# A change to a kernel

A Trainium2 kernel in raw Bass. Each change is traced through the code before it is run; then its result is given, and at the end why.

## The inputs

From the reference program:

~~~python
kernel_name = 'mk_conv_preact_d2_conv_nhwc1024_r4_2fc4df'
~~~

The reference program's inputs, by name, type and shape:

~~~text
x: float32 [4, 16, 16, 256]
L0_conv_w_in: float32 [8, 16]
L0_conv_w_qk: float32 [256, 128]
L0_conv_w_out: float32 [16, 8]
L0_conv_rel_bias: float32 [32, 8]
L1_conv_w_qkv: float32 [768, 256]
L1_conv_w_out: float32 [256, 256]
~~~

## The kernel

This version passes the check below. Parts that the changes do not touch are left out, as marked.

~~~python
import math
from contextlib import ExitStack
import numpy as np
import concourse.bass as bass
from concourse import mybir
F32 = mybir.dt.float32
F32R = mybir.dt.float32r
ALU = mybir.AluOpType
ACT = mybir.ActivationFunctionType
AX = mybir.AxisListType
P = 128
BATCH, HEIGHT, WIDTH, CH = 4, 16, 16, 256
TOK = HEIGHT * WIDTH
TT = TOK // P
CT = CH // P
HD = 16
HA = 8
HB = 16
CHUNK = 4 * WIDTH
NCH = TOK // CHUNK
GRP = 32
# ... lines 22 to 27 stand in the diff
BLK = 8
# ... lines 29 to 44 stand in the diff
    n = np.abs(rel)
    large = exact + (np.log(np.maximum(n, 1).astype(np.float32) / np.float32(exact))
                     / np.float32(math.log(MAXDIST / exact)) * np.float32(half - exact)).astype(np.int32)
    bucket = (rel >= 0) * half + np.where(n < exact, n, np.minimum(large, half - 1))
    return c, (np.arange(NBUCKET)[:, None] == bucket[None, :]).astype(np.float32)
def build(nc, x, w_in, w_qk, w_outa, rel_bias, w_qkv, w_outb, consts, buckets, out):
    with ExitStack() as ctx:
        def sb(name, shape, dt=F32):
            return ctx.enter_context(nc.sbuf_tensor(name, shape, dt))
        def sem(name):
            return ctx.enter_context(nc.semaphore(name))
        X = sb("X", [P, BATCH, TT, CH])
        Xn = sb("Xn", [P, BATCH, TT, CH])
        X1 = sb("X1", [P, BATCH, TT, CH])
        Xc, Sq = X1, Xn
        Part = sb("Part", [P, 2, BATCH, TT, GRP])
        Mu = sb("Mu", [P, BATCH, GRP])
# ... lines 62 to 75 stand in the diff
        woutas = sb("woutas", [HEIGHT, HA, HD])
        wqk = sb("wqk", [P, 2, P])
        WinK = sb("WinK", [P, TT, P])
        WoutK = sb("WoutK", [P, TT, P])
        WQ = sb("WQ", [P, 2, P])
# ... lines 81 to 83 left out
        XR = sb("XR", [P, CH])
        QH = sb("QH", [P, 2, CH], F32R)
        Qst = sb("Qst", [P, 3, 2, CH], F32R)
        KH = sb("KH", [P, 3, 2, CH], F32R)
# ... lines 88 to 99 left out
        gnb = sb("gnb", [P, CT])
        KORDER = (0, 0, 1, 2, 3, 2, 1)
# ... lines 102 to 112 stand in the diff
        hot, diag = PT[0:NBUCKET, 4, :], PT[0:HA, 5, :]
        NM = sb("NM", [P, 2, 32])
# ... lines 115 to 118 left out
        ON = sb("ON", [P, 2, 2, P])
        OT = sb("OT", [P, 2, 2, P])
        Y = sb("Y", [P, 2, CH])
        bank = [ctx.enter_context(nc.psum_tensor(f"bank{n}", [P, BW], F32)) for n in range(8)]
        S_BANK, Z_BANK, O_BANK, F_BANK, G_BANK = 0, 2, 4, 6, 7
        rows = nc.dram_tensor("bias_rows", (HA, NDIAG), F32, kind="Internal").ap()
# ... lines 125 to 131 stand in the diff
        spread_ready = sem("spread_ready")
        small_done, small_ready = sem("small_done"), sem("small_ready")
# ... lines 134 to 140 stand in the diff
        xn_dve, xn_pool = sem("xn_dve"), sem("xn_pool")
        xr_done, xr_ready = sem("xr_done"), sem("xr_ready")
        q_done, k_done, v_done = sem("q_done"), sem("k_done"), sem("v_done")
        qh_ready, kh_ready, q_ready, k_ready, v_ready = (sem(n) for n in ("qh_ready", "kh_ready", "q_ready", "k_ready", "v_ready"))
        vx_ready = sem("vx_ready")
        xt_done, gm_done, gv_done, xt_ready = sem("xt_done"), sem("gm_done"), sem("gv_done"), sem("xt_ready")
        agg_ready, mom_ready, gve_ready, grs_ready, gnb_ready = (sem(n) for n in ("agg_ready", "mom_ready", "gve_ready", "grs_ready", "gnb_ready"))
# ... lines 148 to 153 stand in the diff
        block = ctx.enter_context(nc.Block())
        def is_a(i):
            return i < BATCH
        def halves(i):
            return i + 1 if is_a(i) else BATCH + 2 * (i - BATCH + 1)
        def grouped(t, b):
            return t[:, b].rearrange("p t (g c) -> p t g c", c=GC)
        def spread(t, b):
            return t[:, b].unsqueeze(1).unsqueeze(3).to_broadcast([P, TT, GRP, GC])
# ... lines 163 to 169 stand in the diff
            sp.dma_start(rb[:], rel_bias).then_inc(rb_in, 16)
            sp.dma_start(hot, buckets).then_inc(hot_in, 16)
            for b in range(1, BATCH):
                sp.dma_start(X[:, b], x[b].rearrange("(t p) c -> p t c", p=P)).then_inc(x_in[b], 16)
# ... lines 174 to 180 stand in the diff
                for cp in range(2):
                    n = halves(i - 1) + cp + 1
                    sp.wait_ge(res_ready, n)
                    sp.dma_start(out[i - BATCH, cp * P:(cp + 1) * P, :], Y[:, cp]).then_inc(y_out[cp], 16)
            for half in range(2):
# ... lines 186 to 213 stand in the diff
                nc.gpsimd.memset(VB[0:CHUNK, n, 0, :, HD:], 1.0).then_inc(fills, 1)
                pool.wait_ge(fills, 4 + 3 * n)
# ... lines 216 to 230 stand in the diff
                else:
                    pool.wait_ge(fills, 11)
# ... lines 233 to 254 left out
                        window_values(i - BATCH)
# ... lines 256 to 291 stand in the diff
                        pe.wait_ge(small_ready, 2)
                    else:
                        pe.wait_ge(xn_pool, i)
                    wait_bank_f(i)
                    for t in range(TT):
                        last = nc.tensor.matmul(f[:, 0:CH], WinK[:, t, :], Xn[:, i, t, :], start=(t == 0), stop=(t == TT - 1))
                    last.then_inc(xr_done, 1)
# ... lines 299 to 315 stand in the diff
                                                    start=(t == 0), stop=(t == TT - 1))
                    last.then_inc(v_done, 1)
            def project_b(i, step):
# ... lines 319 to 328 left out
                if step == 1:
                    pe.wait_ge(agg_ready, b + 1)
# ... lines 331 to 337 stand in the diff
                    nc.tensor.matmul(m[:, 4:4 + CT], con[:, C_GRP:C_GRP + P], mom[:], start=True, stop=True).then_inc(gv_done, 1)
                if step in (3, 4):
                    if step == 3:
# ... lines 341 to 343 left out
                    for g in range(2):
                        for k in range(CT):
                            col = (step - 3) * CH + g * P
# ... lines 347 to 349 left out
                if step == 5:
                    pe.wait_ge(kh_ready, i + 1)
                    for t in range(TT):
                        for k in range(CT):
                            last = nc.tensor.matmul(f[:, t * CH:(t + 1) * CH], XT[:, k, t * P:(t + 1) * P], WT[:, k, 2 * CH:],
                                                    start=(k == 0), stop=(k == CT - 1))
                    last.then_inc(v_done, 1)
# ... lines 357 to 419 stand in the diff
                    pe.wait_ge(q_ready, i + 1)
                    if is_a(i):
                        pe.wait_ge(k_ready, i + 1)
# ... lines 423 to 425 left out
            def shifted(i, u):
                idx = i * BLK + u
# ... lines 428 to 433 left out
            def values(i, half):
                o = bank[O_BANK + half]
                pe.wait_ge(p_ready, i * BLK + 4 * (half + 1))
                if half == 0:
                    if is_a(i):
                        pe.wait_ge(v_ready, v_total(i))
                        if i == 0:
                            pe.wait_ge(fills, 1)
                    else:
# ... lines 443 to 448 stand in the diff
                    else:
                        pe.wait_ge(ot_ready, halves(i - 1))
                if is_a(i):
# ... lines 452 to 458 stand in the diff
                        for c2 in range(2):
                            for hh in range(4):
                                h = 4 * j + hh
# ... lines 462 to 468 stand in the diff
                n = halves(i - 1) + (half if not is_a(i) else 0) if i else 0
                o = bank[O_BANK + half]
                if step == 0:
                    if is_a(i):
                        pe.wait_ge(os_ready, 2 * (i + 1))
                        for nt in range(2):
                            for q in range(2):
                                col = (2 * nt + q) * P
# ... lines 477 to 482 left out
                if step == 1:
                    pe.wait_ge(on_ready, n + 1)
                    t2 = bank[O_BANK + 1] if is_a(i) else o
                    for k in range(2):
                        src = ON[:, k, 0, :] if is_a(i) else ON[:, half, k, :]
                        last = nc.tensor.transpose(t2[:, k * P:(k + 1) * P], src, ident)
                    last.then_inc(t2_done, 1)
                if step == 2:
                    pe.wait_ge(ot_ready, n + 1)
                    if is_a(i):
                        for t in range(TT):
                            last = nc.tensor.matmul(o[:, t * CH:(t + 1) * CH], WoutK[:, t, :],
                                                    OT[:, 0, :, :].rearrange("p a b -> p (a b)"), start=True, stop=True)
                    else:
# ... lines 497 to 530 stand in the diff
                        if u == 0:
# ... lines 532 to 549 left out
        def _(dve):
            V = nc.vector
            V.memset(avg[:], 1.0 / (TOK * GC)).then_inc(dve_fills, 1)
            V.memset(eps[:], EPS).then_inc(dve_fills, 1)
            def part_sums(g, src, which, done):
                b0, b1 = GROUPS[g]
                V.tensor_reduce(Part[:, which, b0:b1].rearrange("p b t g -> p (b t g)"),
# ... lines 557 to 563 stand in the diff
                    part_sums(g, X, 0, part_ready)
                if step == 1:
                    dve.wait_ge(mean_done, g + 1)
                    if g == 0:
                        mean = m[:, 0:GRP].unsqueeze(1).unsqueeze(3).to_broadcast([P, TT, GRP, GC])
                        V.tensor_tensor(grouped(Xc, 0), grouped(X, 0), mean, op=ALU.subtract).then_inc(cent_ready, 1)
                    else:
                        V.tensor_copy(Mu[:, b0:b1].rearrange("p b g -> p (b g)"), m[:, 0:(b1 - b0) * GRP]).then_inc(mu_ready, 1)
                if step == 2:
                    dve.wait_ge(sq_ready, b1)
                    part_sums(g, Sq, 1, part2_ready)
                if step == 3:
                    dve.wait_ge(sd_ready, g + 1)
# ... lines 577 to 583 stand in the diff
                sub = con[:, C_SUB:C_SUB + HD]
                small = bank[Z_BANK]
                V.tensor_tensor(WinK[:].rearrange("p t (h f) -> p (t h) f", f=HD),
                                small[:, 0:TT * HA].unsqueeze(2).to_broadcast([P, TT * HA, HD]),
                                sub.unsqueeze(1).to_broadcast([P, TT * HA, HD]), op=ALU.mult).then_inc(small_ready, 1)
# ... lines 589 to 602 stand in the diff
                        dve.wait_ge(qh_ready, i + 1)
                        V.scalar_tensor_tensor(Qst[:, i % 3].rearrange("p t n -> p (t n)"),
                                               QH[:].rearrange("p t n -> p (t n)").bitcast(F32), con[:, C_LOW:C_LOW + 1], f[:],
                                               ALU.mult, ALU.add).then_inc(q_ready, 1)
                    else:
                        dve.wait_ge(kh_ready, i + 1)
                        V.tensor_tensor(KL[:, i % 3].rearrange("p t n -> p (t n)"), f[:],
                                        KH[:, i % 3].rearrange("p t n -> p (t n)").bitcast(F32), op=ALU.subtract).then_inc(k_ready, 1)
                else:
                    b = i - BATCH
                    if which == 0:
# ... lines 614 to 632 stand in the diff
                        dve.wait_ge(pv_done, 2 * (i - 2))
                    V.tensor_copy(VA[:, i % 3, :, :, 0:HD], f[:, 0:2 * P].rearrange("p (m h d) -> p m h d", m=2, d=HD)).then_inc(v_ready, 1)
                else:
                    b = i - BATCH
                    if b == 0:
                        dve.wait_ge(fills, 11)
                    if b >= 3:
                        dve.wait_ge(pv_done, 2 * (i - 2))
                        dve.wait_ge(vx_ready, 3 * (b - 2))
                    for t in range(TT):
                        V.tensor_copy(VB[:, b % 3, 2 * t + 1, :, 0:HD],
                                      f[:, t * CH:(t + 1) * CH].rearrange("p (h d) -> p h d", d=HD)).then_inc(v_ready, 1)
# ... lines 645 to 673 left out
            def block_max(i, u):
                dve.wait_ge(s_done, i * BLK + u + 1)
                s = bank[S_BANK + u % 2]
# ... lines 677 to 683 stand in the diff
                idx = i * BLK + u
                n = 2 if is_a(i) else 4
                dve.wait_ge(max_ready, idx + 1)
                if idx >= DRING:
                    dve.wait_ge(z_done, idx - DRING + 1)
# ... lines 689 to 694 stand in the diff
                dve.wait_ge(t1_done, n + 1)
                V.reciprocal(RC[:, half, :], o[:].rearrange("p (a z) -> p a z", z=32)[:, :, HD]).then_inc(rc_ready, 1)
# ... lines 697 to 706 left out
            def residual(i, half):
# ... lines 708 to 713 left out
                else:
                    b = i - BATCH
                    if b:
# ... lines 717 to 747 stand in the diff
                                residual(i - 2, 0)
# ... lines 749 to 764 left out
                    if BATCH <= i + 1 < UNITS:
# ... lines 766 to 768 left out
                            queries_keys(i + 1, 0)
# ... lines 770 to 805 stand in the diff
                        if i:
                            act.wait_ge(k_done, i)
                        A.activation(XR[:], f[:, 0:CH], ACT.Copy).then_inc(xr_ready, 1)
# ... lines 809 to 818 left out
                else:
# ... lines 820 to 831 left out
                    if which == 2:
# ... lines 833 to 835 left out
                        src = f[:].rearrange("p (g n) -> p g n", g=2)
                        for slot, c, m in ((0, 0, 1), (1, 0, 4), (5, 2, 1), (6, 1, 1)):
                            last = A.activation(Kf[:, b % 3, :, slot * CHUNK:(slot + m) * CHUNK],
# ... lines 839 to 845 stand in the diff
            def unnormalised(i, half):
# ... lines 847 to 851 left out
            def normalised(i, half):
                n = (halves(i - 1) if i else 0) + (0 if is_a(i) else half)
                t2 = bank[O_BANK + 1] if is_a(i) else bank[O_BANK + half]
                act.wait_ge(t2_done, n + 1)
# ... lines 856 to 874 stand in the diff
                        if u == 0:
# ... lines 876 to 891 left out
    consts, buckets = shape_constants()
# ... lines 893 to 903 left out
~~~

## The check

Each version is built for the chip and then run in the instruction-level simulator with its race detector on. The run must end, and the outputs must be finite and agree with the reference within bounds. A version can fail by a data race, a semaphore race, a deadlock, NaN or inf, wrong values, a read of memory that it has not written, or a refusal by the build. The simulator fills memory that was never written with NaN and refuses most reads of bytes that still belong to an earlier tile. The race detector takes semaphore waits and drains, with what follows from them, as order. Queue order serves between TensorE's matmuls and transposes, except in the row-tile case below; on another engine it does not order a compute instruction's write after an earlier compute instruction's read, whatever the distance. It also counts as data races, when nothing orders them, two engines on one PSUM bank and 32-partition quadrant, reads included; two matmuls from different row tiles of one tiling mode into one bank and quadrant; and two Pool instructions in which different Q7 cores both read or both write the same 16 partitions, the cores being counted from each operand's start partition. A wait on an engine's compute instruction covers its earlier compute instructions. Most reads of SBUF or PSUM bytes last written under another tensor's name are refused, padding included.

## Change 1, to the kernel above

~~~diff
--- before.py
+++ after.py
@@ -22,6 +22,7 @@
 GC = CH // GRP
 EPS = 1e-5
 SCALE = HD ** -0.5
+LOWEST = float(np.finfo(np.float32).min)
 NBUCKET = 32
 MAXDIST = 32
 UNITS = 2 * BATCH
@@ -29,16 +30,17 @@
 BW = 512
 TOEP = CH + P
 NDIAG = 512
-C_ID, C_REV, C_GRP, C_SUB, C_HEAD, C_LOW = 0, P, 2 * P, 3 * P, 3 * P + HD, 3 * P + HD + 8
+C_ID, C_GRP, C_SUB, C_HEAD, C_QUAD, C_HALF, C_LOW = 0, P, 2 * P, 2 * P + HD, 2 * P + HD + 8, 2 * P + HD + 12, 2 * P + HD + 14
 C_END = C_LOW + 1
 def shape_constants():
     p = np.arange(P)
     c = np.zeros((P, C_END), np.float32)
     c[p, C_ID + p] = 1
-    c[p, C_REV + P - 1 - p] = 1
     c[:, C_GRP:C_GRP + P] = (p[:, None] // GC == p[None, :] // GC) / GC
     c[p, C_SUB + p % HD] = 1
     c[p, C_HEAD + p // HD] = 1
+    c[p, C_QUAD + p // HD % 4] = 1
+    c[p, C_HALF + p // HD // 4] = 1
     c[:, C_LOW] = -(p // HD % 2)
     rel = 255 - np.arange(NDIAG)
     half, exact = NBUCKET // 2, NBUCKET // 4
@@ -62,14 +64,14 @@
         Sd = sb("Sd", [P, BATCH, GRP])
         Rs = sb("Rs", [P, BATCH, GRP])
         eps = sb("eps", [P, 1])
+        warm = sb("warm", [P, 2])
         avg = sb("avg", [P, P])
         con = sb("con", [P, C_END])
         minus = sb("minus", [P, P], F32R)
-        revr = sb("revr", [P, P], F32R)
         rb = sb("rb", [NBUCKET, HA])
-        Km = sb("Km", [P, 2, 8, TOK], F32R)
-        Uh = sb("Uh", [P, HA, TOEP], F32R)
-        Ul = sb("Ul", [P, HA, TOEP], F32R)
+        Km = sb("Km", [P, 2, 4, TOK], F32R)
+        Tk = sb("Tk", [P, HA, TOEP])
+        Tq = sb("Tq", [P, HA, TOEP])
         win = sb("win", [HA, HEIGHT])
         wouta = sb("wouta", [HEIGHT, HA])
         wins = sb("wins", [HA, HEIGHT, WIDTH])
@@ -102,11 +104,10 @@
         WINDOW = (0, 1, 5, 3)
         Kf = sb("Kf", [P, 3, 2, len(KORDER) * CHUNK])
         Qn = sb("Qn", [P, 3, 2, TOK])
-        Qs = sb("Qs", [P, 2, 2, 2, 3, CHUNK], F32R)
+        Qs = sb("Qs", [P, 2, 2, NCH, 2, CHUNK], F32R)
         QRING = 3
         Qk = sb("Qk", [P, QRING, BW])
         VB = sb("VB", [P, 3, NCH, HB, 32])
-        U = VB[:, 1:3].rearrange("p a b c n -> p (a b c n)")[:, 0:HA * TOEP].rearrange("p (h n) -> p h n", h=HA)
         PT = sb("PT", [P, BLK, BW])
         wqkv = PT[:, 0:3, :].rearrange("p a (b c) -> p (a b) c", c=CH)
         woutb = PT[:, 3, :].rearrange("p (b c) -> p b c", c=CH)
@@ -125,7 +126,9 @@
         x_in = [sem(f"x_in{b}") for b in range(BATCH)]
         con_in, hot_in, rb_in, win_in, wouta_in = (sem(n) for n in ("con_in", "hot_in", "rb_in", "win_in", "wouta_in"))
         wqk_in, wqkv_in, woutb_in = sem("wqk_in"), sem("wqkv_in"), sem("woutb_in")
-        rows_out, toep_in = sem("rows_out"), sem("toep_in")
+        rows_out = sem("rows_out")
+        TPARTS = 4
+        toep_in = [sem(f"toep_in{n}") for n in range(TPARTS)]
         y_out = [sem(f"y_out{half}") for half in range(2)]
         fills, dve_fills = sem("fills"), sem("dve_fills")
         rounded = sem("rounded")
@@ -134,7 +137,7 @@
         diag_done, diag_ready = sem("diag_done"), sem("diag_ready")
         wqk_done, wqk_ready = sem("wqk_done"), sem("wqk_ready")
         wb_done, wb_ready = sem("wb_done"), sem("wb_ready")
-        uh_ready, ul_ready = sem("uh_ready"), sem("ul_ready")
+        tq_done, tq_ready = sem("tq_done"), sem("tq_ready")
         part_ready, mean_done, mu_ready = sem("part_ready"), sem("mean_done"), sem("mu_ready")
         cent_ready, cent_pool, sq_ready = sem("cent_ready"), sem("cent_pool"), sem("sq_ready")
         part2_ready, var_done, sd_ready, rs_ready = sem("part2_ready"), sem("var_done"), sem("sd_ready"), sem("rs_ready")
@@ -148,6 +151,7 @@
         stat_step, mom_step = sem("stat_step"), sem("mom_step")
         s_done, max_ready, d_ready = sem("s_done"), sem("max_ready"), sem("d_ready")
         km_ready, qk_ready = sem("km_ready"), sem("qk_ready")
+        zb_ready = sem("zb_ready")
         z_done, p_ready, pv_done, os_ready = sem("z_done"), sem("p_ready"), sem("pv_done"), sem("os_ready")
         t1_done, rc_ready, on_ready, t2_done, ot_ready, f_done = (sem(n) for n in ("t1_done", "rc_ready", "on_ready", "t2_done", "ot_ready", "f_done"))
         res_ready = sem("res_ready")
@@ -163,7 +167,8 @@
         def v_total(i):
             return i + 1 if is_a(i) else BATCH + 2 * (i - BATCH + 1)
         AHEAD = 2
-        GROUPS = [(0, 1), (1, BATCH)]
+        GROUPS = [(0, 1), (1, 2), (2, BATCH)]
+        SUM_BANK = [O_BANK + 1, O_BANK, O_BANK + 1]
         @block.sync
         def _(sp):
             sp.dma_start(X[:, 0], x[0].rearrange("(t p) c -> p t c", p=P)).then_inc(x_in[0], 16)
@@ -174,7 +179,9 @@
             sp.wait_ge(diag_ready, 1)
             sp.dma_start(rows, diag).then_inc(rows_out, 16)
             sp.wait_ge(rows_out, 16)
-            sp.dma_start(U, bass.AP(rows.tensor, 0, [[1, P], [NDIAG, HA], [1, TOEP]])).then_inc(toep_in, 16)
+            for n in range(TPARTS):
+                h0, h1 = n * HA // TPARTS, (n + 1) * HA // TPARTS
+                sp.dma_start(Tk[:, h0:h1, :], bass.AP(rows.tensor, h0 * NDIAG, [[1, P], [NDIAG, h1 - h0], [1, TOEP]])).then_inc(toep_in[n], 16)
             sp.dma_start(wqkv, w_qkv.rearrange("(a p) c -> p a c", p=P)).then_inc(wqkv_in, 16)
             sp.dma_start(woutb, w_outb.rearrange("(a p) c -> p a c", p=P)).then_inc(woutb_in, 16)
             for i in range(BATCH, UNITS):
@@ -186,28 +193,20 @@
                 sp.wait_ge(y_out[half], 16 * BATCH)
         @block.gpsimd
         def _(pool):
-            pool.dma_start(con[:], consts).then_inc(con_in, 16)
-            pool.dma_start(win[:], w_in).then_inc(win_in, 16)
-            pool.dma_start(wouta[:], w_outa).then_inc(wouta_in, 16)
-            pool.dma_start(wqk[:], w_qk.rearrange("(a p) c -> p a c", p=P)).then_inc(wqk_in, 16)
             pool.wait_ge(win_in, 16)
             nc.gpsimd.tensor_copy(wins[:], win[:].unsqueeze(2).to_broadcast([HA, HEIGHT, WIDTH])).then_inc(spread_ready, 1)
             pool.wait_ge(wouta_in, 16)
             nc.gpsimd.tensor_copy(woutas[:], wouta[:].unsqueeze(2).to_broadcast([HEIGHT, HA, HD])).then_inc(spread_ready, 1)
             nc.gpsimd.memset(VA[:, :, :, :, HD:], 1.0).then_inc(fills, 1)
             nc.gpsimd.memset(mhalf[:], -0.5).then_inc(fills, 1)
-            pool.wait_ge(mu_ready, 1)
-            for b in range(1, BATCH):
-                nc.gpsimd.tensor_tensor(grouped(Xc, b), grouped(X, b), spread(Mu, b), op=ALU.subtract).then_inc(cent_pool, 1)
-            pool.wait_ge(rs_ready, 2)
-            for b in range(1, BATCH):
-                nc.gpsimd.tensor_tensor(grouped(Xn, b), grouped(Xc, b), spread(Rs, b), op=ALU.mult).then_inc(xn_pool, 1)
-                if b == 1:
-                    for h in range(HA):
-                        pool.wait_ge(uh_ready, h + 1)
-                        nc.gpsimd.tensor_tensor(Ul[:, h], U[:, h], Uh[:, h].bitcast(F32), op=ALU.subtract).then_inc(ul_ready, 1)
+            for g in (1, 2):
+                pool.wait_ge(mu_ready, g)
+                for b in range(*GROUPS[g]):
+                    nc.gpsimd.tensor_tensor(grouped(Xc, b), grouped(X, b), spread(Mu, b), op=ALU.subtract).then_inc(cent_pool, 1)
+                pool.wait_ge(rs_ready, g + 1)
+                for b in range(*GROUPS[g]):
+                    nc.gpsimd.tensor_tensor(grouped(Xn, b)[:, :, ::-1, ::-1], grouped(Xc, b), spread(Rs, b), op=ALU.mult).then_inc(xn_pool, 1)
             for n in range(3):
-                pool.wait_ge(ul_ready, HA)
                 pool.wait_ge(fills, 2 + 3 * n)
                 nc.gpsimd.memset(VB[:, n, 1:, :, HD:], 1.0).then_inc(fills, 1)
                 pool.wait_ge(fills, 3 + 3 * n)
@@ -216,15 +215,16 @@
                 nc.gpsimd.memset(VB[CHUNK:, n, 0], 0.0).then_inc(fills, 1)
             def head_queries(i, u):
                 b, idx = i - BATCH, (i - BATCH) * BLK + u
-                cp, g, quad = u // 4, u // 2 % 2, u % 2
+                c, g = u // 2, u % 2
                 if u == 0:
                     pool.wait_ge(qh_ready, i + 1)
                 if idx >= QRING:
                     pool.wait_ge(z_done, i * BLK + u - QRING + 1)
-                nc.gpsimd.tensor_tensor(Qk[:, idx % QRING, :].rearrange("p (h q) -> p h q", h=4),
-                                        Qn[:, b % 3, g, cp * P:(cp + 1) * P].unsqueeze(1).to_broadcast([P, 4, P]),
-                                        con[:, C_HEAD + 4 * quad:C_HEAD + 4 * quad + 4].unsqueeze(2).to_broadcast([P, 4, P]),
-                                        op=ALU.mult).then_inc(qk_ready, 1)
+                nc.gpsimd.tensor_tensor(
+                    Qk[:, idx % QRING, :].rearrange("p (a v q) -> p v a q", a=4, v=2),
+                    Qn[:, b % 3, g, c * CHUNK:(c + 1) * CHUNK].unsqueeze(1).unsqueeze(1).to_broadcast([P, 2, 4, CHUNK]),
+                    con[:, C_HEAD:C_HEAD + 8].rearrange("p (v a) -> p v a", v=2).unsqueeze(3).to_broadcast([P, 2, 4, CHUNK]),
+                    op=ALU.mult).then_inc(qk_ready, 1)
             def scale_b(b):
                 if b:
                     pool.wait_ge(xt_ready, b)
@@ -256,36 +256,52 @@
         @block.tensor
         def _(pe):
             ident = con[:, C_ID:C_ID + P]
-            pe.wait_ge(con_in, 16)
-            pe.wait_ge(spread_ready, 2)
-            small = bank[Z_BANK]
-            for t in range(TT):
-                lhs = wins[:, t * 8:(t + 1) * 8, :].rearrange("h c f -> h (c f)")
-                nc.tensor.matmul(small[:, t * HA:(t + 1) * HA], lhs, con[0:HA, C_ID:C_ID + HA], start=True, stop=True)
-            lhs = woutas[:].rearrange("c h f -> c (h f)")
-            nc.tensor.matmul(small[:, 64:64 + HEIGHT], lhs, con[0:HEIGHT, C_ID:C_ID + HEIGHT], start=True, stop=True).then_inc(small_done, 1)
-            pe.wait_ge(rb_in, 16)
-            pe.wait_ge(hot_in, 16)
-            nc.tensor.matmul(bank[Z_BANK + 1][0:HA, :], rb[:], hot, start=True, stop=True).then_inc(diag_done, 1)
-            pe.wait_ge(wqk_in, 16)
-            for a in range(2):
-                last = nc.tensor.transpose(bank[O_BANK][:, a * P:(a + 1) * P], wqk[:, a, :], ident)
-            last.then_inc(wqk_done, 1)
+            def small_weights():
+                pe.wait_ge(con_in, 16)
+                pe.wait_ge(spread_ready, 2)
+                small = bank[Z_BANK]
+                for t in range(TT):
+                    lhs = wins[:, t * 8:(t + 1) * 8, :].rearrange("h c f -> h (c f)")
+                    nc.tensor.matmul(small[:, t * HA:(t + 1) * HA], lhs, con[0:HA, C_ID:C_ID + HA], start=True, stop=True)
+                lhs = woutas[:].rearrange("c h f -> c (h f)")
+                nc.tensor.matmul(small[:, 64:64 + HEIGHT], lhs, con[0:HEIGHT, C_ID:C_ID + HEIGHT], start=True, stop=True).then_inc(small_done, 1)
+            def bias_rows():
+                pe.wait_ge(rb_in, 16)
+                pe.wait_ge(hot_in, 16)
+                nc.tensor.matmul(bank[Z_BANK + 1][0:HA, :], rb[:], hot, start=True, stop=True).then_inc(diag_done, 1)
+            def query_key_weights():
+                pe.wait_ge(wqk_in, 16)
+                for a in range(2):
+                    last = nc.tensor.transpose(bank[S_BANK][:, a * P:(a + 1) * P], wqk[:, a, :], ident)
+                last.then_inc(wqk_done, 1)
+            def query_bias(h):
+                if h == 0:
+                    pe.wait_ge(small_ready, 2)
+                    pe.wait_ge(diag_ready, 1)
+                pe.wait_ge(toep_in[h * TPARTS // HA], 16)
+                if h >= 2:
+                    pe.wait_ge(tq_ready, h - 1)
+                for w in range(3):
+                    last = nc.tensor.transpose(bank[Z_BANK + h % 2][:, w * P:(w + 1) * P], Tk[:, h, w * P:(w + 1) * P], ident)
+                last.then_inc(tq_done, 1)
             def moments(g, which, ready, done):
                 b0, b1 = GROUPS[g]
                 pe.wait_ge(ready, g + 1)
-                if g:
+                if g == 2:
                     pe.wait_ge(rs_ready, 1)
                 col = 256 * which
                 for t in range(TT):
-                    last = nc.tensor.matmul(bank[O_BANK + 1][:, col:col + (b1 - b0) * GRP], avg[:],
+                    last = nc.tensor.matmul(bank[SUM_BANK[g]][:, col:col + (b1 - b0) * GRP], avg[:],
                                             Part[:, which, b0:b1, t, :], start=(t == 0), stop=(t == TT - 1))
                 last.then_inc(done, 1)
             def wait_bank_f(i):
                 if i > 0:
-                    pe.wait_ge(v_ready, v_total(i - 1))
+                    if is_a(i - 1):
+                        pe.wait_ge(k_ready, i)
+                    else:
+                        pe.wait_ge(v_ready, v_total(i - 1))
             def project_a(i, step):
-                f = bank[F_BANK]
+                f = bank[G_BANK if step % 2 else F_BANK]
                 if step == 0:
                     if i == 0:
                         pe.wait_ge(xn_dve, 1)
@@ -299,17 +315,18 @@
                 if step == 1:
                     if i == 0:
                         pe.wait_ge(wqk_ready, 2)
+                    else:
+                        pe.wait_ge(v_ready, v_total(i - 1))
                     pe.wait_ge(xr_ready, i + 1)
                     for t in range(2):
-                        last = nc.tensor.matmul(f[:, t * CH:(t + 1) * CH], WQ[:, t, :], XR[:], start=True, stop=True)
+                        last = nc.tensor.matmul(f[:, t * CH:(t + 1) * CH], WQ[:, t, :], XR[:, ::-1], start=True, stop=True)
                     last.then_inc(q_done, 1)
                 if step == 2:
-                    pe.wait_ge(q_ready, i + 1)
                     for t in range(2):
                         last = nc.tensor.matmul(f[:, t * CH:(t + 1) * CH], WK[:, t, :], XR[:], start=True, stop=True)
                     last.then_inc(k_done, 1)
                 if step == 3:
-                    pe.wait_ge(k_ready, i + 1)
+                    pe.wait_ge(q_ready, i + 1)
                     for m in range(2):
                         for t in range(TT):
                             last = nc.tensor.matmul(f[:, m * P:(m + 1) * P], Xn[:, i, t, m * P:(m + 1) * P], WinK[:, t, :],
@@ -331,7 +348,7 @@
                     if b:
                         pe.wait_ge(gve_ready, b)
                     else:
-                        pe.wait_ge(wb_ready, 4)
+                        pe.wait_ge(v_ready, v_total(i - 1))
                     nc.tensor.matmul(m[:, 0:CT], con[:, C_GRP:C_GRP + P], agg[:, :, 0], start=True, stop=True).then_inc(gm_done, 1)
                 if step == 2:
                     pe.wait_ge(mom_ready, b + 1)
@@ -357,63 +374,42 @@
             def scores_a(i, u):
                 s = bank[S_BANK + u % 2]
                 n, q, r = i % 3, u // 4, 32 * (u % 4)
-                if i == 0:
-                    pe.wait_ge(uh_ready, u + 1)
-                for nt in range(2):
-                    for mt in range(2):
-                        col = (nt + 1 - mt) * P
-                        nc.tensor.matmul(s[:, nt * CH + mt * P:nt * CH + (mt + 1) * P], Uh[:, u, col:col + P], revr[:],
-                                         start=(nt + mt == 0), stop=False, skip_group_check=True)
                 for nt in range(2):
                     last = nc.tensor.matmul(s[:, nt * CH:(nt + 1) * CH], Qst[r:r + 32, n, q, nt * P:(nt + 1) * P],
-                                            KH[r:r + 32, n, q, :], start=False, stop=(nt == 1), skip_group_check=True)
+                                            KH[r:r + 32, n, q, :], start=(nt == 0), stop=(nt == 1), skip_group_check=True)
                 return last
             def scores_b(i, u):
-                s = bank[S_BANK + u % 2]
                 b = i - BATCH
-                cp, g, quad = u // 4, u // 2 % 2, u % 2
-                pe.wait_ge(km_ready, 4 * b + u % 4 + 1)
-                for c2 in range(2):
-                    c = 2 * cp + c2
-                    keys = Km[:, g, 4 * quad:4 * quad + 4, :]
-                    if c == 0:
-                        rhs = keys[:, :, 0:CHUNK].unsqueeze(2).to_broadcast([P, 4, 2, CHUNK])
-                    else:
-                        rhs = keys[:, :, (c - 1) * CHUNK:(c + 1) * CHUNK]
-                    pair = Qs[:, b % 2, g, cp].rearrange("p a q -> p (a q)")
-                    last = nc.tensor.matmul(s[:], pair[:, c2 * CHUNK:(c2 + 2) * CHUNK], rhs, start=(c2 == 0), stop=(c2 == 1))
-                return last
+                c, g = u // 2, u % 2
+                if u < 2:
+                    pe.wait_ge(km_ready, 2 * b + g + 1)
+                keys = Km[:, g, :, :]
+                if c == 0:
+                    rhs = keys[:, :, 0:CHUNK].unsqueeze(2).to_broadcast([P, 4, 2, CHUNK])
+                else:
+                    rhs = keys[:, :, (c - 1) * CHUNK:(c + 1) * CHUNK]
+                return nc.tensor.matmul(bank[S_BANK + u % 2][:], Qs[:, b % 2, g, c].rearrange("p v q -> p (v q)"), rhs,
+                                        start=True, stop=True)
             def shifted_a(i, u):
                 z = bank[Z_BANK + u % 2]
                 n, q, r = i % 3, u // 4, 32 * (u % 4)
-                if i == 0:
-                    pe.wait_ge(ul_ready, u + 1)
-                for table in (Uh, Ul):
-                    strip = table[:, u, :]
-                    strip = bass.AP(strip.tensor, strip.offset, [strip.ap[0], [P, 2], [1, CH]])
-                    nc.tensor.matmul(z[:], revr[:], strip, start=(table is Uh), stop=False, skip_group_check=True)
                 zs = z[:].rearrange("p (s n) -> p s n", s=2)
                 nc.tensor.matmul(z[:], minus[:], D[:, (i * BLK + u) % DRING, 0:CH].unsqueeze(1).to_broadcast([P, 2, CH]),
-                                 start=False, stop=False, skip_group_check=True)
+                                 start=True, stop=False, skip_group_check=True)
                 for s in range(2):
-                    mt = 1 - s
                     for keys in (KH, KL):
-                        last = nc.tensor.matmul(zs[:, s, :], keys[r:r + 32, n, q, mt * P:(mt + 1) * P], Qst[r:r + 32, n, q, :],
+                        last = nc.tensor.matmul(zs[:, s, :], keys[r:r + 32, n, q, s * P:(s + 1) * P], Qst[r:r + 32, n, q, :],
                                                 start=False, stop=(s == 1 and keys is KL), skip_group_check=True)
                 return last
             def shifted_b(i, u):
                 z = bank[Z_BANK + u % 2]
                 b = i - BATCH
-                cp, g = u // 4, u // 2 % 2
+                c, g = u // 2, u % 2
                 nc.tensor.matmul(z[:], minus[:], D[:, (i * BLK + u) % DRING, :], start=True, stop=False, skip_group_check=True)
                 pe.wait_ge(qk_ready, b * BLK + u + 1)
-                heads = Qk[:, (b * BLK + u) % QRING, :].rearrange("p (h c q) -> p h c q", h=4, c=2)
-                zs = z[:].rearrange("p (h c q) -> p h c q", h=4, c=2)
-                for c2 in range(2):
-                    w = WINDOW[2 * cp + c2] * CHUNK
-                    last = nc.tensor.matmul(zs[:, :, c2, :], Kf[:, b % 3, g, w:w + 2 * CHUNK], heads[:, :, c2, :],
-                                            start=False, stop=(c2 == 1), skip_group_check=True)
-                return last
+                w = WINDOW[c] * CHUNK
+                return nc.tensor.matmul(z[:], Kf[:, b % 3, g, w:w + 2 * CHUNK], Qk[:, (b * BLK + u) % QRING, :],
+                                        start=False, stop=True, skip_group_check=True)
             def scores(i, u):
                 idx = i * BLK + u
                 if u == 0:
@@ -443,6 +439,7 @@
                         pe.wait_ge(vx_ready, 3 * (i - BATCH + 1))
                     if i == 0:
                         pe.wait_ge(wb_ready, 4)
+                        pe.wait_ge(rs_ready, 3)
                 if i > 0:
                     if half == 0 or not is_a(i - 1):
                         pe.wait_ge(res_ready, halves(i - 1) - (0 if is_a(i - 1) else 1 - half))
@@ -452,7 +449,7 @@
                     for mt in range(2):
                         for hh in range(4):
                             last = nc.tensor.matmul(o[32 * hh:32 * hh + 32, 0:CH], VA[:, i % 3, mt, 4 * half + hh, :],
-                                                    PT[:, 4 * half + hh, (1 - mt) * CH:(2 - mt) * CH],
+                                                    PT[:, 4 * half + hh, mt * CH:(mt + 1) * CH],
                                                     start=(mt == 0), stop=(mt == 1))
                 else:
                     for j in range(4):
@@ -462,7 +459,7 @@
                                 col = j * P + c2 * CHUNK
                                 last = nc.tensor.matmul(o[32 * hh:32 * hh + 32, col:col + CHUNK],
                                                         VB[:, (i - BATCH) % 3, 2 * half + c2, h, :],
-                                                        PT[:, 4 * half + j, hh * P + c2 * CHUNK:hh * P + (c2 + 1) * CHUNK],
+                                                        PT[:, 4 * half + 2 * c2 + j // 2, hh * P + j % 2 * CHUNK:hh * P + (j % 2 + 1) * CHUNK],
                                                         start=True, stop=True)
                 last.then_inc(pv_done, 1)
             def finish(i, half, step):
@@ -497,34 +494,49 @@
                         for g in range(2):
                             last = nc.tensor.matmul(o[:, 0:CH], OT[:, half, g, :], WoT[:, g, :], start=(g == 0), stop=(g == 1))
                     last.then_inc(f_done, 1)
-            def weights_b():
-                pe.wait_ge(wqkv_in, 16)
-                pe.wait_ge(woutb_in, 16)
-                pe.wait_ge(small_ready, 2)
-                pe.wait_ge(diag_ready, 1)
-                pe.wait_ge(wqk_ready, 2)
-                pe.wait_ge(rs_ready, 2)
-                for n in range(4):
-                    for m in range(4):
-                        if n < 3:
-                            src = wqkv[:, 2 * n + m % 2, (m // 2) * P:(m // 2 + 1) * P]
-                        else:
-                            src = woutb[:, m % 2, (m // 2) * P:(m // 2 + 1) * P]
-                        last = nc.tensor.transpose(bank[Z_BANK + n][:, m * P:(m + 1) * P], src, ident)
-                    last.then_inc(wb_done, 1)
+            def weights_b(n):
+                if n == 0:
+                    pe.wait_ge(wqkv_in, 16)
+                    pe.wait_ge(rs_ready, 2)
+                else:
+                    pe.wait_ge(wb_ready, n)
+                if n == 3:
+                    pe.wait_ge(woutb_in, 16)
+                for m in range(4):
+                    if n < 3:
+                        src = wqkv[:, 2 * n + m % 2, (m // 2) * P:(m // 2 + 1) * P]
+                    else:
+                        src = woutb[:, m % 2, (m // 2) * P:(m // 2 + 1) * P]
+                    last = nc.tensor.transpose(bank[O_BANK][:, m * P:(m + 1) * P], src, ident)
+                last.then_inc(wb_done, 1)
             pe.wait_ge(dve_fills, 1)
             moments(0, 0, part_ready, mean_done)
+            bias_rows()
             moments(0, 1, part2_ready, var_done)
-            for step in range(4):
-                project_a(0, step)
+            small_weights()
+            project_a(0, 0)
+            query_key_weights()
             moments(1, 0, part_ready, mean_done)
+            project_a(0, 1)
+            project_a(0, 2)
             moments(1, 1, part2_ready, var_done)
-            weights_b()
-            pe.wait_ge(rounded, 2)
+            project_a(0, 3)
+            query_bias(0)
+            query_bias(1)
+            pe.wait_ge(rounded, 1)
             for i in range(UNITS + 2):
                 for u in range(BLK):
                     if i < UNITS:
                         scores(i, u)
+                    if i == 0:
+                        if u + 2 < HA:
+                            query_bias(u + 2)
+                        if u in (1, 3, 5, 7):
+                            weights_b(u // 2)
+                        if u == 2:
+                            moments(2, 0, part_ready, mean_done)
+                        if u == 5:
+                            moments(2, 1, part2_ready, var_done)
                     if 0 < i <= UNITS:
                         shifted(i - 1, u)
                     if 1 < i <= UNITS + 1:
@@ -557,7 +569,7 @@
                                 src[:, b0:b1].rearrange("p b t (g c) -> p (b t g) c", c=GC), AX.X, ALU.add).then_inc(done, 1)
             def norm_x(g, step):
                 b0, b1 = GROUPS[g]
-                m = bank[O_BANK + 1]
+                m = bank[SUM_BANK[g]]
                 if step == 0:
                     for b in range(b0, b1):
                         dve.wait_ge(x_in[b], 16)
@@ -577,7 +589,7 @@
                     V.reciprocal(Rs[:, b0:b1], Sd[:, b0:b1]).then_inc(rs_ready, 1)
                     if g == 0:
                         dve.wait_ge(rs_ready, 1)
-                        V.tensor_tensor(grouped(Xn, 0), grouped(Xc, 0), spread(Rs, 0), op=ALU.mult).then_inc(xn_dve, 1)
+                        V.tensor_tensor(grouped(Xn, 0)[:, :, ::-1, ::-1], grouped(Xc, 0), spread(Rs, 0), op=ALU.mult).then_inc(xn_dve, 1)
             def small_weights():
                 dve.wait_ge(con_in, 16)
                 dve.wait_ge(small_done, 1)
@@ -589,14 +601,15 @@
                 V.tensor_tensor(WoutK[:].rearrange("p t (c f) -> p (t c) f", f=WIDTH),
                                 small[:, 64:64 + HEIGHT].unsqueeze(2).to_broadcast([P, HEIGHT, WIDTH]),
                                 sub.unsqueeze(1).to_broadcast([P, HEIGHT, WIDTH]), op=ALU.mult).then_inc(small_ready, 1)
+            def query_key_weights():
                 dve.wait_ge(wqk_done, 1)
                 for k, w in enumerate((WQ, WK)):
-                    src = bank[O_BANK][:, 0:2 * P].rearrange("p (h k d) -> p h k d", k=2, d=HD)[:, :, k, :]
+                    src = bank[S_BANK][:, 0:2 * P].rearrange("p (h k d) -> p h k d", k=2, d=HD)[:, :, k, :]
                     V.tensor_copy(w[:].rearrange("p t (h r d) -> p (t h) r d", r=2, d=HD),
                                   src.unsqueeze(2).to_broadcast([P, HA, 2, HD])).then_inc(wqk_ready, 1)
             def queries_keys(i, which):
-                f = bank[F_BANK]
                 if is_a(i):
+                    f = bank[G_BANK if which == 0 else F_BANK]
                     if which == 0:
                         if i >= 3:
                             dve.wait_ge(z_done, BLK * (i - 2))
@@ -614,19 +627,21 @@
                         dve.wait_ge(qh_ready, i + 1)
                         if b >= 2:
                             dve.wait_ge(s_done, BLK * (i - 1))
-                        V.tensor_copy(Qs[:, b % 2, :, :, 0:3:2, :], Qn[:, b % 3].rearrange("p g (a c q) -> p g a c q", a=2, c=2)).then_inc(q_ready, 1)
-            def head_keys(i, part):
+                        for v in range(2):
+                            last = V.tensor_scalar(Qs[:, b % 2, :, :, v, :], Qn[:, b % 3].rearrange("p g (c q) -> p g c q", c=NCH),
+                                                   con[:, C_HALF + v:C_HALF + v + 1], None, ALU.mult)
+                        last.then_inc(q_ready, 1)
+            def head_keys(i, g):
                 b = i - BATCH
-                g, quad = part // 2, part % 2
                 dve.wait_ge(kh_ready, i + 1)
                 if b:
-                    dve.wait_ge(s_done, BLK * (i - 1) + 4 + part + 1)
-                for h in range(4 * quad, 4 * quad + 4):
-                    last = V.tensor_scalar(Km[:, g, h, :], Kf[:, b % 3, g, CHUNK:CHUNK + TOK],
-                                           con[:, C_HEAD + h:C_HEAD + h + 1], None, ALU.mult)
+                    dve.wait_ge(s_done, BLK * (i - 1) + 7 + g)
+                for a in range(4):
+                    last = V.tensor_scalar(Km[:, g, a, :], Kf[:, b % 3, g, CHUNK:CHUNK + TOK],
+                                           con[:, C_QUAD + a:C_QUAD + a + 1], None, ALU.mult)
                 last.then_inc(km_ready, 1)
             def value_rows(i):
-                f = bank[F_BANK]
+                f = bank[G_BANK if is_a(i) else F_BANK]
                 dve.wait_ge(v_done, i + 1)
                 if is_a(i):
                     if i >= 3:
@@ -677,7 +692,13 @@
                 if i >= 2:
                     dve.wait_ge(d_ready, (i - 2) * BLK + u + 1)
                 if is_a(i):
-                    V.tensor_reduce(NM[:, i % 2, 2 * u:2 * u + 2], s[:].rearrange("p (n m) -> p n m", n=2), AX.X, ALU.max).then_inc(max_ready, 1)
+                    if i == 0:
+                        dve.wait_ge(tq_ready, u + 1)
+                    for nt in range(2):
+                        half = s[:, nt * CH:(nt + 1) * CH]
+                        last = V.tensor_tensor_reduce(half, half, Tq[:, u, nt * P:nt * P + CH],
+                                                      1.0, LOWEST, ALU.add, ALU.max, NM[:, i % 2, 2 * u + nt:2 * u + nt + 1])
+                    last.then_inc(max_ready, 1)
                 else:
                     V.tensor_reduce(NM[:, i % 2, 4 * u:4 * u + 4], s[:].rearrange("p (h m) -> p h m", h=4), AX.X, ALU.max).then_inc(max_ready, 1)
             def diagonal(i, u):
@@ -689,6 +710,12 @@
                 V.tensor_tensor(D[:, idx % DRING, 0:n * P].rearrange("p (h q) -> p h q", h=n),
                                 con[:, C_ID:C_ID + P].unsqueeze(1).to_broadcast([P, n, P]),
                                 NM[:, i % 2, n * u:n * u + n].unsqueeze(2).to_broadcast([P, n, P]), op=ALU.mult).then_inc(d_ready, 1)
+            def biased(i, u):
+                z = bank[Z_BANK + u % 2][:].rearrange("p (s n) -> p s n", s=2)
+                dve.wait_ge(z_done, i * BLK + u + 1)
+                strip = Tk[:, u, :]
+                strip = bass.AP(strip.tensor, strip.offset, [strip.ap[0], [P, 2], [1, CH]])
+                V.tensor_tensor(z, z, strip, op=ALU.add).then_inc(zb_ready, 1)
             def divide(i, half):
                 n = (halves(i - 1) if i else 0) + (0 if is_a(i) else half)
                 o = bank[O_BANK + half]
@@ -717,31 +744,38 @@
                         dve.wait_ge(y_out[half], 16 * b)
                     V.tensor_tensor(Y[:, half], o[:, 0:CH], X1[:, b, half, :], op=ALU.add).then_inc(res_ready, 1)
             norm_x(0, 0)
-            norm_x(1, 0)
-            small_weights()
+            norm_x(0, 1)
             dve.wait_ge(diag_done, 1)
             V.tensor_copy(diag, bank[Z_BANK + 1][0:HA, :]).then_inc(diag_ready, 1)
-            norm_x(0, 1)
             norm_x(0, 2)
+            norm_x(1, 0)
             norm_x(0, 3)
-            V.tensor_copy(revr[:], con[:, C_REV:C_REV + P]).then_inc(rounded, 1)
-            for n in range(2):
-                V.tensor_scalar(Qs[:, n, :, :, 1, :], con[:, C_ID:C_ID + CHUNK].unsqueeze(1).unsqueeze(1).to_broadcast([P, 2, 2, CHUNK]),
-                                0.0, None, ALU.mult)
+            small_weights()
+            norm_x(1, 1)
+            query_key_weights()
             V.tensor_scalar(minus[:], con[:, C_ID:C_ID + P], 0.0, -1.0, ALU.mult, ALU.add).then_inc(rounded, 1)
             queries_keys(0, 0)
             queries_keys(0, 1)
-            value_rows(0)
-            norm_x(1, 1)
             norm_x(1, 2)
             norm_x(1, 3)
+            value_rows(0)
+            norm_x(2, 0)
             for i in range(UNITS + 2):
                 for u in range(BLK):
                     ahead = (i - 1) * BLK + u + AHEAD
                     if 0 <= ahead < UNITS * BLK:
                         diagonal(ahead // BLK, ahead % BLK)
+                    if 0 < i <= BATCH:
+                        biased(i - 1, u)
                     if i < UNITS:
                         block_max(i, u)
+                    if i == 0:
+                        if u == 2:
+                            norm_x(2, 1)
+                        if u == 5:
+                            norm_x(2, 2)
+                        if u == 7:
+                            norm_x(2, 3)
                     if 1 < i <= UNITS + 1:
                         if not is_a(i - 2):
                             if u == 0:
@@ -770,36 +804,37 @@
                         if u == 6:
                             value_rows(i + 1)
                             head_keys(i + 1, 0)
+                        if u == 7:
                             head_keys(i + 1, 1)
-                        if u == 7:
-                            head_keys(i + 1, 2)
-                            head_keys(i + 1, 3)
                     if 0 < i <= UNITS and not is_a(i - 1) and u == 6:
                         divide(i - 1, 0)
         @block.scalar
         def _(act):
             A = nc.scalar
+            act.dma_start(con[:], consts).then_inc(con_in, 16)
+            act.dma_start(win[:], w_in).then_inc(win_in, 16)
+            act.dma_start(wouta[:], w_outa).then_inc(wouta_in, 16)
+            act.dma_start(wqk[:], w_qk.rearrange("(a p) c -> p a c", p=P)).then_inc(wqk_in, 16)
             act.wait_ge(dve_fills, 2)
-            def squares(g):
-                b0, b1 = GROUPS[g]
-                for b in range(b0, b1):
-                    if g == 0:
-                        act.wait_ge(cent_ready, 1)
-                    else:
-                        act.wait_ge(cent_pool, b)
-                    A.activation(Sq[:, b], Xc[:, b], ACT.Square).then_inc(sq_ready, 1)
+            A.activation(warm[:, 0:1], eps[:], ACT.Sqrt)
+            def squares(b):
+                if b == 0:
+                    act.wait_ge(cent_ready, 1)
+                else:
+                    act.wait_ge(cent_pool, b)
+                A.activation(Sq[:, b], Xc[:, b], ACT.Square).then_inc(sq_ready, 1)
             def deviation(g):
                 b0, b1 = GROUPS[g]
                 act.wait_ge(var_done, g + 1)
-                A.activation(Sd[:, b0:b1].rearrange("p b g -> p (b g)"), bank[O_BANK + 1][:, 256:256 + (b1 - b0) * GRP],
+                A.activation(Sd[:, b0:b1].rearrange("p b g -> p (b g)"), bank[SUM_BANK[g]][:, 256:256 + (b1 - b0) * GRP],
                              ACT.Sqrt, bias=eps[:]).then_inc(sd_ready, 1)
             def weights_b(n):
                 act.wait_ge(wb_done, n + 1)
-                src = bank[Z_BANK + n][:].rearrange("p (k r) -> p k r", k=2)
+                src = bank[O_BANK][:].rearrange("p (k r) -> p k r", k=2)
                 dst = WT[:, :, n * CH:(n + 1) * CH] if n < 3 else WoT[:]
                 A.activation(dst, src, ACT.Copy).then_inc(wb_ready, 1)
             def projected(i, which):
-                f = bank[F_BANK]
+                f = bank[G_BANK if is_a(i) and which == 1 else F_BANK]
                 if is_a(i):
                     if which == 0:
                         act.wait_ge(xr_done, i + 1)
@@ -839,7 +874,10 @@
                                                 src[:, :, c * CHUNK:(c + m) * CHUNK], ACT.Copy)
                         last.then_inc(kh_ready, 1)
             def probabilities(i, u):
-                act.wait_ge(z_done, i * BLK + u + 1)
+                if is_a(i):
+                    act.wait_ge(zb_ready, i * BLK + u + 1)
+                else:
+                    act.wait_ge(z_done, i * BLK + u + 1)
                 if i >= 1 and u % 4 == 0:
                     act.wait_ge(pv_done, 2 * (i - 1) + u // 4 + 1)
                 A.activation(PT[:, u, :], bank[Z_BANK + u % 2][:], ACT.Exp, scale=SCALE).then_inc(p_ready, 1)
@@ -856,19 +894,31 @@
                 if i:
                     act.wait_ge(f_done, halves(i - 1) - (0 if is_a(i - 1) else 1 - half))
                 A.activation(OT[:, 0 if is_a(i) else half].rearrange("p a b -> p (a b)"), t2[:, 0:2 * P], ACT.Copy).then_inc(ot_ready, 1)
+            def query_bias(h):
+                act.wait_ge(tq_done, h + 1)
+                A.activation(Tq[:, h, :], bank[Z_BANK + h % 2][:, 0:TOEP], ACT.Copy).then_inc(tq_ready, 1)
             squares(0)
             deviation(0)
-            for which in range(3):
-                projected(0, which)
+            projected(0, 0)
             squares(1)
+            projected(0, 1)
+            projected(0, 2)
             deviation(1)
-            act.wait_ge(toep_in, 16)
-            for h in range(HA):
-                A.activation(Uh[:, h], U[:, h], ACT.Copy).then_inc(uh_ready, 1)
-            for n in range(4):
-                weights_b(n)
+            query_bias(0)
+            query_bias(1)
             for i in range(UNITS + 2):
                 for u in range(BLK):
+                    if i == 0:
+                        if u + 2 < HA:
+                            query_bias(u + 2)
+                        if u in (1, 3, 5, 7):
+                            weights_b(u // 2)
+                        if u == 3:
+                            squares(2)
+                            squares(3)
+                        if u == 6:
+                            deviation(2)
+                            A.activation(warm[:, 1:2], eps[:], ACT.Exp)
                     if 0 < i <= UNITS:
                         probabilities(i - 1, u)
                     if 1 < i <= UNITS + 1:
~~~

### Trace

1. Hunks in order.
- Constants: `C_REV` goes; `C_QUAD`, `C_HALF`, `LOWEST` come.
- SBUF: `warm`, `Tk`, `Tq` new; `revr`, `Uh`, `Ul`, `U` gone; `Km` has 4 slots; `Qs` is [2,2,4,2,64].
- Semaphores: `toep_in[0..3]`, `tq_done`, `tq_ready`, `zb_ready`.
- `GROUPS` becomes three; `SUM_BANK` = 5, 4, 5.
- SP: four DMAs into `Tk`.
- Pool: four DMAs move to ACT; `Xn` written reversed; `head_queries` re-indexed.
- PE: prologue split and reordered; steps 1, 3 of `project_a` use bank 7; `query_bias` uses banks 2, 3; `weights_b(n)` bank 4; scores and shifted lose the bias matmuls; `PT` indices change.
- DVE: `tensor_tensor_reduce` in place, `biased`, new `Qs`, `Km`.
- ACT: two `warm` writes, `query_bias`, wait on `zb_ready`.

2. `warm`. ACT writes `warm[:, 0:1]` after `dve_fills` 2 (covers `eps`) and later `warm[:, 1:2]`. The bytes are disjoint, nothing reads them, sqrt and exp of 1e-5 are finite.

3. Banks 2, 3 in the prologue. `bias_rows` writes bank 3, DVE reads it after `diag_done`; `small_weights` writes bank 2, DVE reads after `small_done`. `query_bias(0)` waits `small_ready` 2 and `diag_ready` 1. h = 2..7 waits `tq_ready` h-1, the ACT copy of h-2, same bank. `toep_in[h*4//8]`: h = 0,1→0; 6,7→3, matching `h0, h1` = (0,2)..(6,8). Does `shifted(0,0)` overwrite bank 2 before ACT's copy of h = 6? `shifted`'s waits are left out; `D` comes from `diagonal(0,0)`, issued at ahead = -8+6+2 = 0, i.e. i = 0, u = 6, after `block_max(0,5)`, which waits `tq_ready` 6 only. However `weights_b(3)` at u = 7 waits `wb_ready` 3, ACT's `weights_b(2)` at u = 5, issued after `query_bias(7)` on ACT (u+2 = 7). That wait covers the earlier copies.

4. Bank 4. `moments(1, 0)` writes it; DVE copies to `Mu` after `mean_done` 2. `moments(1, 1)` waits `part2_ready` 2, a later DVE instruction. `deviation(1)` reads after `var_done` 2. `weights_b(0)` waits `rs_ready` 2, which follows `sd_ready` 2. n = 1..3 wait `wb_ready` n; `values(0,0)` waits `wb_ready` 4. The chain is complete.

5. Bank 5. Group 0: DVE reads the mean, ACT reads the variance after `var_done` 1, behind `part2_ready` 1. Group 2 waits `rs_ready` 1; `moments(2, 1)` waits `part2_ready` 3, after the `Mu` copy; `values` gains `rs_ready` 3. Counts: `part_ready` order g = 0,1,2; `sq_ready` b1 = 1, 2, 4; `cent_pool` b = 1,2,3; `mu_ready` 1, 2. All agree.

6. Sq/Xn alias, `Xc, Sq = X1, Xn`. Pool writes `Xn[b]` after `rs_ready` g+1, a DVE instruction after the `Sq` reduce. `xn_pool` i = batch i; batch 2 needs `rs_ready` 3, given at DVE i = 0, u = 7. When PE calls `project_a(2, 0)` is left out; only unit 1 is needed during i = 0.

7. Bank 0. `query_key_weights` on PE waits only `wqk_in`; `con_in` was waited in `small_weights()` earlier. `scores(0,0)` writes bank 0 after `project_a(0,1)` waited `wqk_ready` 2.

8. Banks 6, 7 for A units. Step 0 writes 6 after `k_ready` i (last reader of unit i-1). Step 1 writes 7 after `v_ready`. Step 2 writes 6 without its old `q_ready` wait; the reader of step 0's result is the `XR` copy, and step 1 waited `xr_ready` i+1. Step 3 writes 7 after `q_ready` i+1, which follows `qh_ready`. `XR` rewrite waits `k_done` i. First B unit: `wait_bank_f(4)` waits `k_ready` 4; step 1 waits `v_ready` 4. The PE transposes of step 0 and which bank `m` is are left out.

9. Score banks 0, 1. `block_max` for A now writes the bank in place. nt = 0 has `start=True`, which clears the written bits of the whole bank; nt = 1 with `start=False` finds clear bits and overwrites, as the Trainium skill, PSUM — Partial Sum Buffer, states. The two DVE halves touch columns 0:256 and 256:512 and different `NM` columns. Was `half` read by an earlier DVE instruction without order? The previous use is two blocks back, separated by PE's rewrite; its wait in `scores` is left out, and `s_done` carries it. One PSUM tensor input, one SBUF input, fp32 output: legal. Row tile r = 32·(u%4): u and u+2 share a bank, separated through the same waits.

10. `shifted_a`. The `minus` matmul now starts the group, full 128 rows, followed by 32-row matmuls of one row tile, as before. `biased(i-1,u)` waits `z_done`, ACT waits `zb_ready` i·8+u+1 (1..32). `Tk[:, u]` visibility to DVE: `block_max(0,u)` waited `tq_ready` u+1, which follows `toep_in`. Strip reaches 128+255 = 383 < 384.

11. Deadlock at i = 0? PE u = 2 needs `part_ready` 3 (DVE prologue end); DVE u = 2 needs `mean_done` 3; ACT u = 3 needs `cent_pool` 2, 3 from `mu_ready` 2; PE u = 5 needs `part2_ready` 3 from DVE u = 5 after `block_max(0,5)`, whose score precedes it on PE. In steady state DVE runs `diagonal(+2)`, `biased(i-1,u)`, `block_max(i,u)`; `z_done` needs PE's `scores(i,u)`, which needs `block_max` of u-2. `diagonal`'s `z_done` wait depends on `DRING`, left out; it refers to an older block. `rounded` now has one increment and one wait of 1.

12. Values, A. Old strip: with `revr`, key row p' = 127-p, slot s ↔ mt = 1-s, index 128s+127-p+n = 255+n-key, so rel = key-query. New: index p+128s+n. `Xn` channels reversed fully (group and lane), so key slot κ is true 255-κ, index = 255-key+n, with queries restored by `XR[:, ::-1]`. Same rel. Values come from the same reversed `Xn`, and `PT` uses mt directly. `Tq[q', 128w+p]` = row[p+128w+q']; slice nt·128+κ gives q+κ. Consistent. The residual of A is left out; `Rs` and `Xc` stay unreversed.

13. Values, B. Head = 4v+a: `C_HALF` = p//16//4, `C_QUAD` = p//16%4. Score rows (v,q), columns (a, 128 keys): product nonzero only at head 4v+a. `D` columns (a, row (v,q)) match `Qk` layout (a v q). `PT` slot 4·half+2·c2+j//2 = 2c+g, column hh·128+v·64, h = 4j+hh = 8g+4v+hh. Matches. `WINDOW` pairs (0,0),(0,1),(2,1),(2,3); max is order-free.

14. `Km`, `Qs`. `head_keys` waits `s_done` 8(i-1)+7+g: u = 6, 7 are the last readers. It is called at u = 6, 7 of that unit, so reachable. `km_ready` 2b+g+1 matches two increments. `Qs` halves v are disjoint, fully written; wait 8(i-1) kept. The Pool `fills` chain no longer needs `ul_ready`, since `U` is gone.

15. Space per partition: `Km` 16→8 KiB, `revr` gone, `Tk`+`Tq` equal `Uh`+`Ul`, `Qs` 6→8 KiB. It shrinks.

16. No fault was found in the printed lines. Riskiest: bank 3 reuse by `shifted(0,1)` after the copy of h = 7, closed by `pe.wait_ge(wb_ready, n)` at n = 3. Remaining doubt lies in reversed strides, the in-place reduce and left-out waits. The forecast is a pass.

Verdict before the run: it passes the check (chance of passing: 66 in 100).

### Result

The version passed the check.

## Why change 1 passed

A near version failed with a data race:

~~~text
RaceCondition: Single-core race (core 0)
WRITE(junk) without proper synchronization with prior op WRITE(junk) which is DVE instruction #22, but this WRITE is only synchronized with DVE instructions through #18.
Prior Instruction I-1594 : DVE TENSOR_TENSOR_REDUCE_ADD_MAX wait:S[tq_ready]>=1 out=[dt.float32@junk_set:[[256, 128], [1, 256]], dt.float32@NM_set:[[64, 128], [1, 1]]] in=[dt.float32@bank0_set:[[512, 128], [1, 256]], dt.float32@Tq_set:[[3072, 128], [1, 256]], -340282346638528860000000000000000000000, 1] isa_opcode=174 verify=True op_name=TENSOR_TENSOR_REDUCE_ADD_MAX rd1_en=True subdim=0 shape=CustomDveShape.TTSS imm2=0.0 row=1 perf_max=0 stateful=False 
[cut]
~~~

From that version to this one:

~~~diff
--- before.py
+++ after.py
@@ -73,5 +73,4 @@
         Tk = sb("Tk", [P, HA, TOEP])
         Tq = sb("Tq", [P, HA, TOEP])
-        junk = sb("junk", [P, CH])
         win = sb("win", [HA, HEIGHT])
         wouta = sb("wouta", [HEIGHT, HA])
@@ -697,5 +696,6 @@
                         dve.wait_ge(tq_ready, u + 1)
                     for nt in range(2):
-                        last = V.tensor_tensor_reduce(junk[:], s[:, nt * CH:(nt + 1) * CH], Tq[:, u, nt * P:nt * P + CH],
+                        half = s[:, nt * CH:(nt + 1) * CH]
+                        last = V.tensor_tensor_reduce(half, half, Tq[:, u, nt * P:nt * P + CH],
                                                       1.0, LOWEST, ALU.add, ALU.max, NM[:, i % 2, 2 * u + nt:2 * u + nt + 1])
                     last.then_inc(max_ready, 1)
~~~

The easiest place to break is the A branch of `block_max`, where one `tensor_reduce` became two back-to-back DVE instructions with no wait between them. Each has a full-size elementwise output besides the `NM` column. The line `half = s[:, nt * CH:(nt + 1) * CH]`, passed as output and input, keeps it right: nt = 0 touches columns 0:256, nt = 1 columns 256:512, and the `NM` columns are `2 * u + nt`. No byte is written twice in the loop.

In the near version both trips wrote `junk[:]`. The message reports WRITE(junk) against a prior WRITE(junk), I-1594, the nt = 0 instruction of the first block (`wait:S[tq_ready]>=1`, `bank0_set`). The later writer is cut off; in the code the next writer of `junk` is the nt = 1 trip, with no wait before it. The rule comes from the check and the message: two DVE writes to the same bytes count as unordered unless a semaphore wait or an explicit drain covers the first.

The kernel before the change had no such output; its `tensor_reduce` wrote only `NM`, guarded by the `d_ready` wait. The in-place write's order against PE's next scores in that bank rests on left-out waits in `scores`; the run found no race. Whether the `junk` overlap harms a chip, and how the in-place form behaves there: not run.

The trace in hindsight. Step 9 decided it: the two halves touch disjoint columns and different `NM` columns. One reason in step 9 is not false but rests, as the step says, on a left-out wait: "`s_done` carries it". `s_done` orders DVE after PE's rewrite only; PE's order after the earlier DVE access needs a wait inside the left-out part of `scores`. Step 3 noted that the waits of `shifted` are left out; its cover through `wb_ready` 3 holds as printed. Steps 6, 8, 11 and 12 rested on left-out lines (call point of `project_a(2, 0)`, bank `m`, `DRING`, the A residual). The result settles, for the simulator, the doubts about reversed strides, the in-place reduce and the unseen waits.

To carry over. When a reduce is replaced by a fused DVE instruction issued in a loop, check where its elementwise output lands on each trip. Consecutive trips need disjoint bytes, or a semaphore wait or an explicit drain between them, even for a throwaway output.
